# Attention score matmuls issued in pairs: the static order's cost model and the tensor engine's wait for free score banks

A Trainium2 kernel in raw Bass, reviewed for correctness before it was run.

## The reference

~~~python
import numpy as np
import jax
import jax.numpy as jnp
def _softmax(x, axis=-1):
    return jax.nn.softmax(x, axis=axis)
def _gelu(x):
    return jax.nn.gelu(x, approximate=True)
def _silu(x):
    return jax.nn.silu(x)
def _sigmoid(x):
    return jax.nn.sigmoid(x)
def _layernorm(x, axis=-1, eps=1e-05):
    m = jnp.mean(x, axis=axis, keepdims=True)
    v = jnp.var(x, axis=axis, keepdims=True)
    return (x - m) / jnp.sqrt(v + eps)
def _scatter_add(tgt, idx, src, axis=0):
    return tgt.at[idx].add(src)
def _segment_sum(src, seg, n):
    return jax.ops.segment_sum(src, seg, n)
kernel_name = 'mk_hybrid_d1_jaxref_r4_5baa11'
def setup_inputs(seed: int=0):
    np.random.seed(seed)
    _w = jnp.asarray
    def _L0_attn_a_setup():
        import jax, jax.numpy as jnp
        import numpy as np
        LN_EPS = 1e-05
        def _s4_block(x, Wi, bi, Wf, bf, Wo, bo, Ws, bs, gamma, beta):
            i = jax.nn.sigmoid(jnp.einsum('bsd,de->bse', x, Wi) + bi)
            f = jax.nn.sigmoid(jnp.einsum('bsd,de->bse', x, Wf) + bf)
            o = jax.nn.sigmoid(jnp.einsum('bsd,de->bse', x, Wo) + bo)
            s = jnp.tanh(jnp.einsum('bsd,de->bse', x, Ws) + bs)
            def step(h, fis):
                f_t, i_t, s_t = fis
                h = f_t * h + i_t * s_t
                return (h, h)
            B, S, D = x.shape
            h0 = jnp.zeros((B, D), x.dtype)
            fT = jnp.swapaxes(f, 0, 1)
            iT = jnp.swapaxes(i, 0, 1)
            sT = jnp.swapaxes(s, 0, 1)
            _, hT = jax.lax.scan(step, h0, (fT, iT, sT))
            h = jnp.swapaxes(hT, 0, 1)
            y = o * h
            z = x + y
            mu = jnp.mean(z, axis=-1, keepdims=True)
            var = jnp.var(z, axis=-1, keepdims=True)
            return (z - mu) * jax.lax.rsqrt(var + LN_EPS) * gamma + beta
        key = jax.random.key(seed)
        ks = jax.random.split(key, 11)
        B, S, D = (8, 512, 256)
        scale = 1.0 / np.sqrt(D)
        x = jax.random.normal(ks[0], (B, S, D), dtype=jnp.float32)
        def lin(k):
            kw, kb = jax.random.split(k)
            W = jax.random.uniform(kw, (D, D), jnp.float32, -scale, scale)
            b = jax.random.uniform(kb, (D,), jnp.float32, -scale, scale)
            return (W, b)
        Wi, bi = lin(ks[1])
        Wf, bf = lin(ks[2])
        Wo, bo = lin(ks[3])
        Ws, bs = lin(ks[4])
        gamma = jnp.ones((D,), jnp.float32)
        beta = jnp.zeros((D,), jnp.float32)
        return {'x': x, 'Wi': Wi, 'bi': bi, 'Wf': Wf, 'bf': bf, 'Wo': Wo, 'bo': bo, 'Ws': Ws, 'bs': bs, 'gamma': gamma, 'beta': beta}
    _L0_attn_a_in = _L0_attn_a_setup()
    def _L0_attn_b_setup():
        import jax, jax.numpy as jnp
        import numpy as np
        import math
        B, T, D = (2, 1024, 256)
        H = 16
        HEAD_DIM = D // H
        CHUNK = 64
        def chunked_attention(q, k, v, chunk_size, scale):
            Bq, Hq, Tq, hd = q.shape
            S = k.shape[2]
            nc = Tq // chunk_size
            q_chunks = q.reshape(Bq, Hq, nc, chunk_size, hd).transpose(2, 0, 1, 3, 4)
            starts = jnp.arange(nc, dtype=jnp.int32) * chunk_size
            k_pos = jnp.arange(S)
            def body(carry, xs):
                qc, start = xs
                scores = jnp.einsum('bhqd,bhkd->bhqk', qc, k) * scale
                q_pos = start + jnp.arange(chunk_size)
                causal_mask = k_pos[None, :] > q_pos[:, None]
                scores = jnp.where(causal_mask[None, None], -jnp.inf, scores)
                m = jnp.max(scores, axis=-1, keepdims=True)
                m = jnp.where(jnp.isinf(m), jnp.zeros_like(m), m)
                p = jax.nn.softmax(scores - m, axis=-1)
                oc = jnp.einsum('bhqk,bhkd->bhqd', p, v)
                return (carry, oc)
            _, outs = jax.lax.scan(body, None, (q_chunks, starts))
            return outs.transpose(1, 2, 0, 3, 4).reshape(Bq, Hq, Tq, hd)
        key = jax.random.key(seed)
        ks = jax.random.split(key, 9)
        s = 1.0 / math.sqrt(D)
        return {'x': jax.random.normal(ks[0], (B, T, D), dtype=jnp.float32), 'Wq': jax.random.normal(ks[1], (D, D), dtype=jnp.float32) * s, 'bq': jax.random.normal(ks[2], (D,), dtype=jnp.float32) * 0.01, 'Wk': jax.random.normal(ks[3], (D, D), dtype=jnp.float32) * s, 'bk': jax.random.normal(ks[4], (D,), dtype=jnp.float32) * 0.01, 'Wv': jax.random.normal(ks[5], (D, D), dtype=jnp.float32) * s, 'bv': jax.random.normal(ks[6], (D,), dtype=jnp.float32) * 0.01, 'Wo': jax.random.normal(ks[7], (D, D), dtype=jnp.float32) * s, 'bo': jax.random.normal(ks[8], (D,), dtype=jnp.float32) * 0.01}
    _L0_attn_b_in = _L0_attn_b_setup()
    def _L0_ffn_setup():
        import jax, jax.numpy as jnp
        import numpy as np
        DIM = 256
        def _reference_tuple_inner(x, W_r, W_k, W_v, mu_r, mu_k):
            B, T, C = x.shape
            x_prev = jnp.concatenate([jnp.zeros((B, 1, C), x.dtype), x[:, :-1, :]], axis=1)
            xr = mu_r * x + (1.0 - mu_r) * x_prev
            xk = mu_k * x + (1.0 - mu_k) * x_prev
            r = jax.nn.sigmoid(jnp.einsum('btc,dc->btd', xr, W_r))
            k = jnp.einsum('btc,dc->btd', xk, W_k)
            k_act = jnp.square(jax.nn.relu(k))
            out = r * jnp.einsum('btc,dc->btd', k_act, W_v)
            new_state = x[:, -1, :]
            return (out, new_state)
        key = jax.random.key(seed)
        ks = jax.random.split(key, 6)
        B, T, C = (8, 512, DIM)
        x = jax.random.normal(ks[0], (B, T, C), dtype=jnp.float32)
        s = 1.0 / np.sqrt(C)
        W_r = jax.random.uniform(ks[1], (C, C), jnp.float32, -s, s)
        W_k = jax.random.uniform(ks[2], (C, C), jnp.float32, -s, s)
        W_v = jax.random.uniform(ks[3], (C, C), jnp.float32, -s, s)
        mu_r = jax.random.uniform(ks[4], (C,), jnp.float32)
        mu_k = jax.random.uniform(ks[5], (C,), jnp.float32)
        return {'x': x, 'W_r': W_r, 'W_k': W_k, 'W_v': W_v, 'mu_r': mu_r, 'mu_k': mu_k}
    _L0_ffn_in = _L0_ffn_setup()
    _d = {'L0_attn_a_x': _L0_attn_a_in['x'], 'L0_attn_a_Wi': _L0_attn_a_in['Wi'], 'L0_attn_a_bi': _L0_attn_a_in['bi'], 'L0_attn_a_Wf': _L0_attn_a_in['Wf'], 'L0_attn_a_bf': _L0_attn_a_in['bf'], 'L0_attn_a_Wo': _L0_attn_a_in['Wo'], 'L0_attn_a_bo': _L0_attn_a_in['bo'], 'L0_attn_a_Ws': _L0_attn_a_in['Ws'], 'L0_attn_a_bs': _L0_attn_a_in['bs'], 'L0_attn_a_gamma': _L0_attn_a_in['gamma'], 'L0_attn_a_beta': _L0_attn_a_in['beta'], 'L0_attn_b_Wq': _L0_attn_b_in['Wq'], 'L0_attn_b_bq': _L0_attn_b_in['bq'], 'L0_attn_b_Wk': _L0_attn_b_in['Wk'], 'L0_attn_b_bk': _L0_attn_b_in['bk'], 'L0_attn_b_Wv': _L0_attn_b_in['Wv'], 'L0_attn_b_bv': _L0_attn_b_in['bv'], 'L0_attn_b_Wo': _L0_attn_b_in['Wo'], 'L0_attn_b_bo': _L0_attn_b_in['bo'], 'L0_ffn_W_r': _L0_ffn_in['W_r'], 'L0_ffn_W_k': _L0_ffn_in['W_k'], 'L0_ffn_W_v': _L0_ffn_in['W_v'], 'L0_ffn_mu_r': _L0_ffn_in['mu_r'], 'L0_ffn_mu_k': _L0_ffn_in['mu_k']}
    _x0 = _d['L0_attn_a_x']
    _d['L0_attn_a_x'] = jax.random.normal(jax.random.fold_in(jax.random.key(seed), 1), (1, 4096, 256), dtype=_x0.dtype)
    del _x0
    return _d
def reference(L0_attn_a_x, L0_attn_a_Wi, L0_attn_a_bi, L0_attn_a_Wf, L0_attn_a_bf, L0_attn_a_Wo, L0_attn_a_bo, L0_attn_a_Ws, L0_attn_a_bs, L0_attn_a_gamma, L0_attn_a_beta, L0_attn_b_Wq, L0_attn_b_bq, L0_attn_b_Wk, L0_attn_b_bk, L0_attn_b_Wv, L0_attn_b_bv, L0_attn_b_Wo, L0_attn_b_bo, L0_ffn_W_r, L0_ffn_W_k, L0_ffn_W_v, L0_ffn_mu_r, L0_ffn_mu_k):
    def _L0_attn_a_ref(x, Wi, bi, Wf, bf, Wo, bo, Ws, bs, gamma, beta):
        import jax, jax.numpy as jnp
        import numpy as np
        LN_EPS = 1e-05
        def _s4_block(x, Wi, bi, Wf, bf, Wo, bo, Ws, bs, gamma, beta):
            i = jax.nn.sigmoid(jnp.einsum('bsd,de->bse', x, Wi) + bi)
            f = jax.nn.sigmoid(jnp.einsum('bsd,de->bse', x, Wf) + bf)
            o = jax.nn.sigmoid(jnp.einsum('bsd,de->bse', x, Wo) + bo)
            s = jnp.tanh(jnp.einsum('bsd,de->bse', x, Ws) + bs)
            def step(h, fis):
                f_t, i_t, s_t = fis
                h = f_t * h + i_t * s_t
                return (h, h)
            B, S, D = x.shape
            h0 = jnp.zeros((B, D), x.dtype)
            fT = jnp.swapaxes(f, 0, 1)
            iT = jnp.swapaxes(i, 0, 1)
            sT = jnp.swapaxes(s, 0, 1)
            _, hT = jax.lax.scan(step, h0, (fT, iT, sT))
            h = jnp.swapaxes(hT, 0, 1)
            y = o * h
            z = x + y
            mu = jnp.mean(z, axis=-1, keepdims=True)
            var = jnp.var(z, axis=-1, keepdims=True)
            return (z - mu) * jax.lax.rsqrt(var + LN_EPS) * gamma + beta
        return _s4_block(x, Wi, bi, Wf, bf, Wo, bo, Ws, bs, gamma, beta)
    def _L0_attn_b_ref(x, Wq, bq, Wk, bk, Wv, bv, Wo, bo):
        import jax, jax.numpy as jnp
        import numpy as np
        import math
        B, T, D = (2, 1024, 256)
        H = 16
        HEAD_DIM = D // H
        CHUNK = 64
        def chunked_attention(q, k, v, chunk_size, scale):
            Bq, Hq, Tq, hd = q.shape
            S = k.shape[2]
            nc = Tq // chunk_size
            q_chunks = q.reshape(Bq, Hq, nc, chunk_size, hd).transpose(2, 0, 1, 3, 4)
            starts = jnp.arange(nc, dtype=jnp.int32) * chunk_size
            k_pos = jnp.arange(S)
            def body(carry, xs):
                qc, start = xs
                scores = jnp.einsum('bhqd,bhkd->bhqk', qc, k) * scale
                q_pos = start + jnp.arange(chunk_size)
                causal_mask = k_pos[None, :] > q_pos[:, None]
                scores = jnp.where(causal_mask[None, None], -jnp.inf, scores)
                m = jnp.max(scores, axis=-1, keepdims=True)
                m = jnp.where(jnp.isinf(m), jnp.zeros_like(m), m)
                p = jax.nn.softmax(scores - m, axis=-1)
                oc = jnp.einsum('bhqk,bhkd->bhqd', p, v)
                return (carry, oc)
            _, outs = jax.lax.scan(body, None, (q_chunks, starts))
            return outs.transpose(1, 2, 0, 3, 4).reshape(Bq, Hq, Tq, hd)
        Bx, Tx, Dx = x.shape
        scale = 1.0 / math.sqrt(HEAD_DIM)
        def proj(W, b):
            y = x @ W.T + b
            return y.reshape(Bx, Tx, H, HEAD_DIM).transpose(0, 2, 1, 3)
        q = proj(Wq, bq)
        k = proj(Wk, bk)
        v = proj(Wv, bv)
        out = chunked_attention(q, k, v, CHUNK, scale)
        out = out.transpose(0, 2, 1, 3).reshape(Bx, Tx, Dx)
        return out @ Wo.T + bo
    def _L0_ffn_ref(x, W_r, W_k, W_v, mu_r, mu_k):
        import jax, jax.numpy as jnp
        import numpy as np
        DIM = 256
        def _reference_tuple_inner(x, W_r, W_k, W_v, mu_r, mu_k):
            B, T, C = x.shape
            x_prev = jnp.concatenate([jnp.zeros((B, 1, C), x.dtype), x[:, :-1, :]], axis=1)
            xr = mu_r * x + (1.0 - mu_r) * x_prev
            xk = mu_k * x + (1.0 - mu_k) * x_prev
            r = jax.nn.sigmoid(jnp.einsum('btc,dc->btd', xr, W_r))
            k = jnp.einsum('btc,dc->btd', xk, W_k)
            k_act = jnp.square(jax.nn.relu(k))
            out = r * jnp.einsum('btc,dc->btd', k_act, W_v)
            new_state = x[:, -1, :]
            return (out, new_state)
        return _reference_tuple_inner(x, W_r, W_k, W_v, mu_r, mu_k)[0]
    x = L0_attn_a_x
    x = x + _L0_attn_a_ref(_layernorm(x, axis=-1), L0_attn_a_Wi, L0_attn_a_bi, L0_attn_a_Wf, L0_attn_a_bf, L0_attn_a_Wo, L0_attn_a_bo, L0_attn_a_Ws, L0_attn_a_bs, L0_attn_a_gamma, L0_attn_a_beta)
    x = x + _L0_ffn_ref(_layernorm(x, axis=-1), L0_ffn_W_r, L0_ffn_W_k, L0_ffn_W_v, L0_ffn_mu_r, L0_ffn_mu_k)
    x = x + _L0_attn_b_ref(_layernorm(x, axis=-1), L0_attn_b_Wq, L0_attn_b_bq, L0_attn_b_Wk, L0_attn_b_bk, L0_attn_b_Wv, L0_attn_b_bv, L0_attn_b_Wo, L0_attn_b_bo)
    x = x + _L0_ffn_ref(_layernorm(x, axis=-1), L0_ffn_W_r, L0_ffn_W_k, L0_ffn_W_v, L0_ffn_mu_r, L0_ffn_mu_k)
    return x
_drawn_inputs = setup_inputs
def setup_inputs(seed=0):
    import zlib
    import numpy as np
    out = dict(_drawn_inputs(seed))
    spreads = {'L0_attn_a_gamma': (1.0, 0.2), 'L0_attn_a_beta': (0.0, 0.1)}
    factors = {'L0_attn_a_Wi': 2.963,
     'L0_attn_a_bi': 42.079,
     'L0_attn_a_Wf': 4.962,
     'L0_attn_a_bf': 51.506,
     'L0_attn_a_Wo': 2.991,
     'L0_attn_a_bo': 43.478,
     'L0_attn_a_bs': 6.723,
     'L0_attn_b_bq': 64.0,
     'L0_attn_b_bk': 64.0,
     'L0_attn_b_bv': 8.0,
     'L0_attn_b_bo': 8.0,
     'L0_ffn_W_r': 3.223,
     'L0_ffn_mu_r': 6.54}
    for name, (base, spread) in spreads.items():
        noise = np.random.default_rng([zlib.crc32(name.encode()), seed]).standard_normal(out[name].shape)
        drawn = base * np.exp(spread * noise) if base else spread * noise
        out[name] = jnp.asarray(drawn.astype(out[name].dtype))
    for name, factor in factors.items():
        out[name] = (out[name] * factor).astype(out[name].dtype)
    return out
~~~

## The kernel before

This version passed the check below.

Parts that the change does not touch are left out, as marked.

~~~python
from contextlib import ExitStack
import numpy as np
import concourse.bass as bass
from concourse import mybir
F32 = mybir.dt.float32
BF16 = mybir.dt.bfloat16
F16 = mybir.dt.float16
I32 = mybir.dt.int32
ALU = mybir.AluOpType
ACT = mybir.ActivationFunctionType
AX = mybir.AxisListType
P = 128
TOKENS, DIM = 4096, 256
CHUNK = 512
CHUNKS = TOKENS // CHUNK
TT = CHUNK // P
CT = DIM // P
HEADS, HD = 16, 16
HG = 4
GROUPS = HEADS // HG
EPS = 1e-5
SCALE = HD ** -0.5
MASKED = -1e30
SLOT = CT * CHUNK
Q_PARTS = (0, 0, 1)
K_PARTS = (0, 1, 0)
PAIRS = HG // 2
HALF = P // 2
SCORE_ROWS = HD * len(Q_PARTS)
MAX_ROWS = 2
STACK = SCORE_ROWS + MAX_ROWS
QK_SCALE = 2.0 ** 6
ROW_UNIT = 2.0 ** 15
TOP = 2.0 ** 13
EXPONENT = 0x7F800000
VW = HD + 1
SHIFT_AHEAD = 1
SEEN, FREED = 230, 150
MASKING = 900
PLACING = 3500
WORTH = 500
RANK = ["scores", "pv", "max"]
Q_RING = 4
SPAN = 512
AHEAD = 16 * SPAN
STEPS = [(g, c if g % 2 == 0 else CHUNKS - 1 - c) for g in range(GROUPS) for c in range(CHUNKS)]
def first_jobs():
    order = []
    for t in range(CHUNKS + 2):
        for name, c in (("yT", t - 1), ("r", t - 2), ("k", t - 2), ("x1T", t), ("kv", t - 2), ("f", t), ("i", t),
                        ("s", t), ("o", t), ("bound", t), ("x3T", t - 2), ("x2T", t - 1), ("q", t - 2), ("kk", t - 2),
                        ("v", t - 2)):
            if 0 <= c < (1 if name == "bound" else CHUNKS):
                order.append((name, c))
    return order
def last_jobs():
    order = []
    for t in range(CHUNKS + 2):
        for name, c in (("x4T", t - 1), ("aT", t), ("kv", t - 2), ("proj", t), ("r", t - 1), ("k", t - 1)):
            if 0 <= c < CHUNKS:
                order.append((name, c))
    return order
def attention_order():
    def pe_ns(n):
        return 3 + n / 2.4
    def act_ns(n):
        return 50 + n / 1.2
    def dve_ns(n):
        return 64 + n / 0.96
    maxima = []
    for s, (g, c) in enumerate(STEPS):
        for qt in range(TT):
            for u in range(PAIRS):
                keys = (c * TT + qt + 1) * P
                for a in range(0, keys, SPAN):
                    maxima.append((s, qt, u, a, min(a + SPAN, keys)))
    widths = [2 * (m[4] - m[3]) for m in maxima]
    upto = [sum(1 for m in maxima if m[0] <= s) for s in range(len(STEPS))]
    work = [sum(widths[:n]) for n in upto]
    tiles = [(s, j) for s, (g, c) in enumerate(STEPS) for j in range(TT * (c + 1))]
    order = []
    pe = act = dve = 0.0
    slot_free, bank_free = [0.0, 0.0], [0.0, 0.0, 0.0]
    shift_at, placed_at, exp_at, copied_at = {}, {}, {}, {}
    jobs = scored = summed = made = 0
    made_work = 0
    shifted = outs = 0
    def job(cost):
        nonlocal pe, jobs
        pe = max(pe, slot_free[jobs % 2]) + cost
        jobs += 1
        return pe + SEEN
    while summed < len(tiles) or outs < len(STEPS):
        s_now = tiles[scored // HG][0] if scored < HG * len(tiles) else len(STEPS) - 1
        can = {}
        if made < upto[min(s_now + Q_RING - 1, len(STEPS) - 1)]:
            can["max"] = slot_free[jobs % 2]
        if shifted < len(STEPS) and made >= upto[shifted] and shifted <= s_now + SHIFT_AHEAD:
            can["shift"] = max(slot_free[jobs % 2], shift_at[shifted] + FREED)
        if scored < HG * len(tiles) and tiles[scored // HG][0] in placed_at:
            if scored // HG < summed + 3:
                can["scores"] = max(bank_free[scored % 3], placed_at[tiles[scored // HG][0]])
        if summed < len(tiles) and scored >= HG * (summed + 1):
            s, j = tiles[summed]
            can["pv"] = exp_at[summed] + FREED
            if j == 0 and s:
                can["pv"] = max(can["pv"], copied_at[s - 1] + FREED)
        if outs in copied_at:
            can["out"] = max(slot_free[jobs % 2], copied_at[outs] + FREED)
        s, j = tiles[min(scored // HG, len(tiles) - 1)]
        whole = TT * (STEPS[s][1] + 1)
        after = min(s + 1, len(STEPS) - 1)
        due = work[s] + (work[after] - work[s]) * (j + 1) / whole + AHEAD
        late = made_work < due
        rank = ["shift", "out"] + (["max", "pv", "scores"] if late else RANK)
        ready = [k for k in rank if k in can and can[k] <= pe]
        kind = ready[0] if ready else min((k for k in rank if k in can), key=lambda k: can[k])
        if kind == "pv" and late and "max" in can and can["max"] <= pe + WORTH:
            kind = "scores" if "scores" in ready else "max"
        if kind == "max":
            m = maxima[made]
            seen = job(pe_ns(widths[made] // 2) + 60)
            dve = max(dve, seen) + dve_ns(widths[made])
            slot_free[(jobs - 1) % 2] = dve + FREED
            order.append(("max", *m))
            made_work += widths[made]
            made += 1
            if made in upto:
                dve += 1500
                shift_at[upto.index(made)] = dve
        elif kind == "shift":
            pe = max(pe, can["shift"])
            seen = job(240)
            act = max(act, seen) + act_ns(CHUNK)
            slot_free[(jobs - 1) % 2] = act + FREED
            placed_at[shifted] = act + PLACING
            order.append(("shift", shifted))
            shifted += 1
        elif kind == "scores":
            s, j = tiles[scored // HG]
            n = CHUNK - max(0, j - STEPS[s][1] * TT) * P
            pe = max(pe, can["scores"]) + pe_ns(n) / 2
            order.append(("scores", s, j, scored // HG, scored % HG))
            act = max(act, pe + SEEN) + act_ns(n)
            bank_free[scored % 3] = act + FREED
            exp_at[scored // HG] = act + (MASKING if n < CHUNK or j == STEPS[s][1] * TT else 0)
            scored += 1
        elif kind == "pv":
            s, j = tiles[summed]
            n = CHUNK - max(0, j - STEPS[s][1] * TT) * P
            pe = max(pe, can["pv"]) + 4 * pe_ns(n)
            order.append(("pv", summed))
            summed += 1
            if j == TT * (STEPS[s][1] + 1) - 1:
                act = max(act, pe + SEEN) + act_ns(CHUNK)
                copied_at[s] = act
        else:
            pe = max(pe, can["out"])
            seen = job(4 * 56)
            dve = max(dve, seen) + 700
            slot_free[(jobs - 1) % 2] = dve + FREED
            order.append(("out", outs))
            outs += 1
    return order
def build(nc, x, Wi, bi, Wf, bf, Wo_gate, bo_gate, Ws, bs, gamma, beta, WqT, bq, WkT, bk, WvT, bv, WoT, bo,
          WrT, WkfT, WvfT, mu_r, mu_k, out):
    with ExitStack() as ctx:
        def sb(name, shape, dt=F32):
            return ctx.enter_context(nc.sbuf_tensor(name, shape, dt))
        def sem(name):
            return ctx.enter_context(nc.semaphore(name))
        weights = {n: sb("w_" + n, [P, CT, DIM]) for n in
                   ("f", "i", "s", "o", "r", "k", "v", "aq", "ak", "av", "ao")}
        gamma_b, beta_b, bv_b, bo_b = (sb(n, [P, DIM]) for n in ("gamma_b", "beta_b", "bv_b", "bo_b"))
        cols = sb("cols", [P, 10, CT])
        COL = {n: k for k, n in enumerate(("f", "i", "s", "o", "aq", "ak", "mu_r", "mu_k", "om_r", "om_k"))}
        ident = sb("ident", [P, P])
        ident_b = sb("ident_b", [P, P], BF16)
        mask_b = sb("mask_b", [P, P], BF16)
        v_aug = sb("v_aug", [P, TOKENS // P, HEADS, VW])
        q_stack = sb("q_stack", [P, Q_RING, PAIRS, CHUNK], F16)
        unit_rows = sb("unit_rows", [MAX_ROWS, CHUNK], F16)
        shift_rows = sb("shift_rows", [HG * MAX_ROWS, 2, CHUNK], F16)
        ones = sb("ones", [P, P])
        ident_h = sb("ident_h", [P, P], F16)
        bound = sb("bound", [P, 4])
        bound_pow = sb("bound_pow", [P, 4])
        bound_exp = sb("bound_exp", [P, 4])
        qk_scale = sb("qk_scale", [P, 2])
        stats = sb("stats", [P, TT, 6])
        mean_var = sb("mean_var", [P, 2, TT, 2])
        var_eps = sb("var_eps", [P, 2, TT])
        rstd = sb("rstd", [P, 2, TT])
        minus_half = sb("minus_half", [P, TT])
        span_max = sb("span_max", [P, 2, TT * HG, TOKENS // SPAN])
        neg_max = sb("neg_max", [P, TT * HG])
        shift_parts = sb("shift_parts", [P, 2, TT * HG, MAX_ROWS], F16)
        inv_sum = sb("inv_sum", [P, 2, TT, HG])
        BLK = TT * DIM
        arena = sb("arena", [P, 31 * BLK + 8])
        def blk(n, k=1):
            return arena[:, n * BLK:(n + k) * BLK]
        def tok(n):
            return blk(n).rearrange("p (t d) -> p t d", t=TT)
        def chan(n):
            return blk(n).rearrange("p (k t) -> p k t", k=CT)
        a_x = [tok(n) for n in (0, 1, 2)]
        a_xn1 = [tok(n) for n in (3, 4)]
        a_x1T = chan(5)
        a_f, a_i, a_s, a_o = (chan(n) for n in (6, 7, 8, 9))
        a_h = [chan(n) for n in (10, 11)]
        a_x1 = [tok(n) for n in (12, 13)]
        a_xn2, a_xn3 = tok(14), tok(15)
        a_xr, a_xk, a_x3T, a_k = (chan(n) for n in (16, 17, 18, 19))
        a_r = tok(20)
        w_squared = blk(21).rearrange("p (w k d) -> p w k d", w=2, k=CT)
        bias_rows = arena[:, 22 * BLK:22 * BLK + 2 * DIM].rearrange("p (w d) -> p w d", w=2)
        a_qp, a_kp = (blk(n).bitcast(F16).rearrange("p (r k t) -> p r k t", r=2, k=CT) for n in (23, 25))
        WT = CHUNK + 1
        a_x2T = [arena[:, 27 * BLK + b * CT * WT:27 * BLK + (b + 1) * CT * WT].rearrange(
            "p (k t) -> p k t", k=CT) for b in range(2)]
        k_stack = blk(0, 8).bitcast(F16).rearrange("p (b u t) -> p b u t", b=2, u=PAIRS)
        probs = blk(16, 6).rearrange("p (b h t) -> p b h t", b=3, h=HG)
        oT = blk(22).rearrange("p (b t) -> p b t", b=2)
        attn = blk(23, 8).rearrange("p (t d) -> p t d", d=DIM)
        c_x = [tok(n) for n in (0, 1, 2, 3)]
        c_aT, c_xr, c_xk, c_k = (chan(n) for n in (4, 5, 6, 7))
        c_r, c_xn4 = tok(8), tok(9)
        c_x4T = [arena[:, 10 * BLK + b * CT * WT:10 * BLK + (b + 1) * CT * WT].rearrange(
            "p (k t) -> p k t", k=CT) for b in range(2)]
        psum = ctx.enter_context(nc.psum_tensor("psum", [P, 4 * SLOT], F32))
        def slot(n):
            return psum[:, n * SLOT:(n + 1) * SLOT]
        def slot_chan(n):
            return slot(n).rearrange("p (k t) -> p k t", k=CT)
        def slot_tok(n):
            return slot(n).rearrange("p (t d) -> p t d", t=TT)
        SCORE_RING = 3
        score_bank = [psum[:, 2 * SLOT + b * CHUNK:2 * SLOT + (b + 1) * CHUNK] for b in range(SCORE_RING)]
        pv_bank = psum[:, 2 * SLOT + 3 * CHUNK:4 * SLOT]
        q_dram = nc.dram_tensor("q_parts", (2, DIM, TOKENS), F16, kind="Internal").ap()
        k_dram = nc.dram_tensor("k_parts", (2, DIM, TOKENS), F16, kind="Internal").ap()
        x2_dram = nc.dram_tensor("x2_rows", (TOKENS, DIM), F32, kind="Internal").ap()
        gates_loaded, rest_loaded = sem("gates_loaded"), sem("rest_loaded")
        x_loaded = [sem(f"x_loaded{b}") for b in range(3)]
        consts_ready = sem("consts_ready")
        job_full = sem("job_full")
        z_ready, i_ready, rkv_ready = sem("z_ready"), sem("i_ready"), sem("rkv_ready")
        dve_step, pool_step = sem("dve_step"), sem("pool_step")
        stats_ready, rstd_ready = sem("stats_ready"), sem("rstd_ready")
        xn1_ready, x1T_ready = sem("xn1_ready"), sem("x1T_ready")
        f_ready, s_ready, o_ready = sem("f_ready"), sem("s_ready"), sem("o_ready")
# ... lines 253 to 267 left out
        span_reduced, attn_ready = sem("span_reduced"), sem("attn_ready")
        scored, exp_done, masked, pv_done = sem("scored"), sem("exp_done"), sem("masked"), sem("pv_done")
        shift_ready = sem("shift_ready")
        shift_placed = [sem(f"shift_placed{b}") for b in range(2)]
# ... lines 272 to 280 left out
        FIRST, LAST, ORDER = first_jobs(), last_jobs(), attention_order()
        FIRST_N = {job: n for n, job in enumerate(FIRST)}
        LAST_N = {job: n for n, job in enumerate(LAST)}
        last_tile = []
        for g, c in STEPS:
            last_tile.append((last_tile[-1] if last_tile else 0) + TT * (c + 1))
        def leave(eng):
            eng.drain().then_inc(phase_a_done, 1)
        def load_k(eng, g, b, c0, c1):
            for half in range(2):
                for i, r in enumerate(K_PARTS):
                    ch = (g * HG + half * PAIRS) * HD
                    src = k_dram[r, ch:ch + PAIRS * HD, c0 * CHUNK:c1 * CHUNK]
                    row = HALF * half + HD * i
                    eng.dma_start(k_stack[row:row + HD, g % 2, :, c0 * CHUNK:c1 * CHUNK],
                                 src.rearrange("(u d) t -> d u t", d=HD)).then_inc(k_loaded[b], 16)
        def head_of(i):
            return (i % 2) * PAIRS + i // 2
        def rows(dram, c):
            return dram[c * CHUNK:(c + 1) * CHUNK, :].rearrange("(t p) d -> p t d", p=P)
        @block.sync
        def _(sp):
# ... lines 303 to 311 left out
            def place_units():
                for half in range(2):
                    row = HALF * half + SCORE_ROWS
                    for b in range(2):
                        for u in range(PAIRS):
                            sp.dma_start(
                                k_stack[row:row + MAX_ROWS, b, u].rearrange("p (c t) -> p c t", t=CHUNK),
                                unit_rows[:].rearrange("p (c t) -> p c t", c=1).to_broadcast(
                                    [MAX_ROWS, CHUNKS, CHUNK])).then_inc(unit_placed, 16)
            def place_shift(s):
                sp.wait_ge(shift_copied, s + 1)
# ... lines 323 to 328 left out
            def load_q(s):
                g, c = STEPS[s]
                if s >= Q_RING:
                    sp.wait_ge(scored, HG * last_tile[s - Q_RING])
                for half in range(2):
                    for i, r in enumerate(Q_PARTS):
                        ch = (g * HG + half * PAIRS) * HD
                        src = q_dram[r, ch:ch + PAIRS * HD, c * CHUNK:(c + 1) * CHUNK]
                        row = HALF * half + HD * i
                        sp.dma_start(q_stack[row:row + HD, s % Q_RING],
# ... lines 339 to 352 left out
            for t in range(2, CHUNKS + 2):
# ... lines 354 to 369 left out
                for dram, parts in ((q_dram, a_qp), (k_dram, a_kp)):
                    for r in range(2):
                        sp.dma_start(dram[r, :, c * CHUNK:(c + 1) * CHUNK].rearrange("(k p) t -> p k t", p=P),
                                     parts[:, r]).then_inc(parts_stored, 16)
            leave(sp)
# ... lines 375 to 381 left out
            place_shift(0)
            for s in range(len(STEPS)):
                if s + 1 < len(STEPS):
                    place_shift(s + 1)
                if s + Q_RING < len(STEPS):
                    load_q(s + Q_RING)
            def load_c(c):
                if c >= 4:
                    sp.wait_ge(stored, 16 * (c - 3))
                sp.dma_start(c_x[c % 4], rows(x2_dram, c)).then_inc(c_loaded[c % 4], 16)
            sp.wait_ge(scored, HG * last_tile[-CHUNKS - 1])
            for c in range(4):
                load_c(c)
# ... lines 395 to 401 left out
        def _(pool):
# ... lines 403 to 454 left out
            for item in ORDER:
                if item[0] == "scores" and item[4] == HG - 1:
                    _, s, j, tile, _ = item
                    g, c = STEPS[s]
                    d = j - c * TT
                    if d >= 0:
                        pool.wait_ge(exp_done, HG * (tile + 1))
                        tri = probs[:, tile % 3, :, d * P:(d + 1) * P]
                        nc.gpsimd.affine_select(out=tri, in_=tri, compare_op=ALU.is_ge, fill=0.0, base=0,
# ... lines 464 to 470 left out
        def _(act):
# ... lines 472 to 475 left out
            for t in range(CHUNKS + 2):
# ... lines 477 to 515 left out
                if 0 <= b < CHUNKS:
                    n = take("x2T", b)
                    if b:
                        act.wait_ge(mix_ready, b)
                    act.activation(a_x2T[(b + 1) % 2][:, :, 0:1], slot_chan(n)[:, :, CHUNK - 1:CHUNK], ACT.Copy)
                    act.activation(a_x2T[b % 2][:, :, 1:], slot_chan(n), ACT.Copy).then_inc(x2T_ready, 1)
                if 0 <= c < CHUNKS:
                    if c == 0:
                        act.wait_ge(qk_scaled, 1)
                    else:
                        act.wait_ge(parts_stored, 4 * 16 * c)
                    for name, bias, parts in (("q", "aq", a_qp), ("kk", "ak", a_kp)):
# ... lines 528 to 533 left out
            jobs = 0
            tiles = 0
            for item in ORDER:
                if item[0] == "max":
                    jobs += 1
                elif item[0] == "shift":
                    s = item[1]
                    act.wait_ge(m_full, jobs + 1)
                    if s >= 2:
                        act.wait_ge(shift_placed[s % 2], 16 * HG * (s // 2))
                    act.activation(shift_rows[:, s % 2], slot(jobs % 2)[0:HG * MAX_ROWS, 0:CHUNK],
                                   ACT.Copy).then_inc(shift_copied, 1)
                    jobs += 1
                elif item[0] == "scores":
                    _, s, j, tile, i = item
                    g, c = STEPS[s]
                    q0 = max(0, j - c * TT) * P
                    if tiles == 0:
                        act.wait_ge(phase_a_done, 5)
                    act.wait_ge(scored, tiles + 1)
                    if c == (0 if g % 2 == 0 else CHUNKS - 1) and j == 0 and i == 0 and 1 <= g < GROUPS - 1:
                        load_k(act, g + 1, (g + 1) % 2, 0, CHUNKS)
                    if i == 0 and tile >= 3:
                        act.wait_ge(pv_done, tile - 2)
                    act.activation(probs[:, tile % 3, head_of(i), q0:], score_bank[tiles % SCORE_RING][:, q0:],
                                   ACT.Exp, scale=SCALE / QK_SCALE).then_inc(exp_done, 1)
                    tiles += 1
                elif item[0] == "pv" and item[1] + 1 in last_tile:
                    s = last_tile.index(item[1] + 1)
                    act.wait_ge(pv_done, item[1] + 1)
# ... lines 564 to 570 left out
            for t in range(CHUNKS + 2):
                b = t - 1
                if 0 <= b < CHUNKS:
                    n = c_take("x4T", b)
                    if b:
                        act.wait_ge(c_mix, b)
                    act.activation(c_x4T[(b + 1) % 2][:, :, 0:1], slot_chan(n)[:, :, CHUNK - 1:CHUNK], ACT.Copy)
                    act.activation(c_x4T[b % 2][:, :, 1:], slot_chan(n), ACT.Copy).then_inc(x4T_ready, 1)
                if t < CHUNKS:
# ... lines 580 to 591 left out
        def _(dve):
# ... lines 593 to 616 left out
            def mix(x_shifted, xr, xk, ready):
# ... lines 618 to 622 left out
                for dst, om in ((xr, "om_r"), (xk, "om_k")):
                    for k in range(CT):
                        ins = nc.vector.scalar_tensor_tensor(
                            out=dst[:, k], in0=x_shifted[:, k, 0:CHUNK], scalar=cols[:, COL[om], k:k + 1],
                            in1=dst[:, k], op0=ALU.mult, op1=ALU.add)
                ins.then_inc(ready, 1)
# ... lines 629 to 667 left out
            for t in range(CHUNKS + 2):
# ... lines 669 to 693 left out
                if a < CHUNKS:
                    dve.wait_ge(f_ready, a + 1)
                    dve.wait_ge(is_ready, a + 1)
                    for k in range(CT):
                        before = a_h[(a + 1) % 2][:, k, CHUNK - 1:CHUNK] if a else 0.0
                        ins = nc.vector.tensor_tensor_scan(a_h[a % 2][:, k], a_f[:, k], a_i[:, k], before,
                                                           ALU.mult, ALU.add)
# ... lines 701 to 732 left out
            for item in ORDER:
                if item[0] == "max":
# ... lines 735 to 741 left out
                    reduced += 1
                    if qt == TT - 1 and u == PAIRS - 1 and k1 == (STEPS[s][1] + 1) * CHUNK:
                        dve.wait_ge(span_reduced, reduced)
                        spans = (k1 + SPAN - 1) // SPAN
# ... lines 746 to 754 left out
                elif item[0] == "out":
                    s = item[1]
                    g, c = STEPS[s]
                    if s == 0:
                        dve.wait_ge(phase_a_done, 5)
                        dve.wait_ge(parts_stored, 4 * 16 * CHUNKS)
                    dve.wait_ge(m_full, jobs + 1)
                    o = slot(jobs % 2)[:, 0:CHUNK].rearrange("p (t h d) -> p t h d", t=TT, h=HG)
                    settle(nc.vector.reciprocal(inv_sum[:, s % 2], o[:, :, :, HD]))
                    nc.vector.tensor_tensor(
# ... lines 765 to 795 left out
        def _(pe):
            FIRST_READ = {"yT": z_ready, "r": r_ready, "k": relu_ready, "x1T": x1T_ready, "kv": rkv_ready,
                          "f": f_ready, "i": i_ready, "s": s_ready, "o": o_ready, "x3T": x3T_ready,
                          "x2T": x2T_ready, "q": part1_ready, "kk": part1_ready, "v": v_ready, "bound": bound_read}
            LAST_READ = {"x4T": x4T_ready, "aT": aT_ready, "kv": c_rkv, "proj": c_x3, "r": c_r_ready,
# ... lines 801 to 825 left out
            for m, (name, c) in enumerate(FIRST):
# ... lines 827 to 830 left out
                        for k in range(CT):
                            ins = nc.tensor.transpose(slot_tok(n)[:, j, k * P:(k + 1) * P],
                                                      a_o[:, k, j * P:(j + 1) * P], ident[:])
                elif name == "r":
                    pe.wait_ge(mix_ready, c + 1)
                    if c == 0:
                        pe.wait_ge(rest_loaded, 16 * 17)
                    ins = tokens_out(n, weights["r"], a_xr)
                elif name == "k":
                    ins = channels_out(n, weights["k"], a_xk)
                elif name == "x1T":
                    pe.wait_ge(xn1_ready, c + 1)
                    ins = to_channels(n, a_xn1[c % 2])
                elif name == "kv":
                    pe.wait_ge(k2_ready, c + 1)
                    ins = tokens_out(n, weights["v"], a_k)
                elif name in ("f", "i", "s", "o"):
                    if name == "f":
                        pe.wait_ge(x1T_ready, c + 1)
                        pe.wait_ge(gates_loaded, 16 * 8)
                    ins = channels_out(n, weights[name], a_x1T)
                elif name == "bound":
                    pe.wait_ge(consts_ready, 5)
                    pe.wait_ge(w_squared_ready, 1)
                    for w in range(2):
                        for k in range(CT):
                            ins = nc.tensor.matmul(slot(n)[:, w * CHUNK:w * CHUNK + DIM], ones[:], w_squared[:, w, k],
                                                   start=(k == 0), stop=(k == CT - 1))
                elif name == "x3T":
                    pe.wait_ge(xn3_ready, c + 1)
                    ins = to_channels(n, a_xn3)
                elif name == "x2T":
                    pe.wait_ge(xn2_ready, c + 1)
                    ins = to_channels(n, a_xn2)
                elif name == "q":
                    pe.wait_ge(x3T_ready, c + 1)
                    if c == 0:
                        pe.wait_ge(qk_scaled, 1)
                    ins = channels_out(n, weights["aq"], a_x3T)
                elif name == "kk":
                    ins = channels_out(n, weights["ak"], a_x3T)
                elif name == "v":
                    ins = tokens_out(n, weights["av"], a_x3T)
                ins.then_inc(job_full, 1)
            leave(pe)
            pe.wait_ge(part1_ready, 2 * CHUNKS)
            pe.wait_ge(v_ready, CHUNKS)
            scores = 0
            q_seen, k_seen = -1, -1
            reads = []
            spans_sent = 0
            def claim_m(read, value):
                if len(reads) >= 2:
                    pe.wait_ge(*reads[-2])
                reads.append((read, value))
                return (len(reads) - 1) % 2
            for item in ORDER:
                if item[0] == "max":
                    _, s, qt, u, k0, k1 = item
                    g, c = STEPS[s]
                    spans_sent += 1
                    n = claim_m(span_reduced, spans_sent)
                    if s != q_seen:
                        q_seen = s
                        pe.wait_ge(q_loaded[s % Q_RING], 16 * 2 * len(Q_PARTS) * (s // Q_RING + 1))
                    if (g, c) != k_seen:
                        k_seen = (g, c)
                        if g == 0:
                            b = {0: 0, CHUNKS - 1: 1}.get(c, 3)
                            pe.wait_ge(k_loaded[b], 16 * 2 * len(K_PARTS))
                        elif g == 1:
                            pe.wait_ge(k_loaded[2], 16 * 2 * len(K_PARTS))
                        else:
                            pe.wait_ge(k_loaded[g % 2], 16 * 2 * len(K_PARTS) * 2)
                    ends = k1 == (c * TT + qt + 1) * P
                    for half in range(2):
                        row = HALF * half
                        ins = nc.tensor.matmul(slot_chan(n)[:, half, 0:k1 - k0],
                                               q_stack[row:row + SCORE_ROWS, s % Q_RING, u, qt * P:(qt + 1) * P],
                                               k_stack[row:row + SCORE_ROWS, g % 2, u, k0:k1],
                                               start=True, stop=not ends)
                    if ends:
                        for half in range(2):
                            ins = nc.tensor.matmul(slot_chan(n)[:, half, k1 - P - k0:k1 - k0], ident_b[:], mask_b[:],
                                                   start=False, stop=True)
                    ins.then_inc(m_full, 1)
                elif item[0] == "shift":
                    s = item[1]
                    n = claim_m(shift_copied, s + 1)
                    pe.wait_ge(shift_ready, s + 1)
                    for qt in range(TT):
                        ins = nc.tensor.matmul(
                            slot(n)[0:HG * MAX_ROWS, qt * P:(qt + 1) * P],
                            shift_parts[:, s % 2, qt * HG:(qt + 1) * HG, :].rearrange("p h r -> p (h r)"),
                            ident_h[:], start=True, stop=True)
                    ins.then_inc(m_full, 1)
                elif item[0] == "scores":
                    _, s, j, tile, i = item
                    g, c = STEPS[s]
                    q0 = max(0, j - c * TT) * P
                    row, u = HALF * (i % 2), i // 2
                    if j == 0 and i == 0:
                        pe.wait_ge(shift_placed[s % 2], 16 * HG * (s // 2 + 1))
                        if s == 0:
                            pe.wait_ge(unit_placed, 16 * 4 * PAIRS)
                    if scores >= SCORE_RING:
                        pe.wait_ge(exp_done, scores - SCORE_RING + 1)
                    nc.tensor.matmul(score_bank[scores % SCORE_RING][:, q0:],
                                     k_stack[row:row + STACK, g % 2, u, j * P:(j + 1) * P],
                                     q_stack[row:row + STACK, s % Q_RING, u, q0:], start=True, stop=True).then_inc(scored, 1)
                    scores += 1
                elif item[0] == "pv":
                    tile = item[1]
                    s = next(k for k, e in enumerate(last_tile) if tile < e)
                    g, c = STEPS[s]
                    j = tile - (last_tile[s] - TT * (c + 1))
                    d = j - c * TT
                    if d >= 0:
                        pe.wait_ge(masked, s * TT + d + 1)
                    else:
                        pe.wait_ge(exp_done, HG * (tile + 1))
                    if j == 0:
                        if s == 0:
                            pe.wait_ge(pv_cleared, 1)
                        else:
                            pe.wait_ge(o_copied, s)
                    q0 = max(0, d) * P
                    for h in range(HG):
                        ins = nc.tensor.matmul(pv_bank[32 * h:32 * h + VW, q0:], v_aug[:, j, g * HG + h, :],
                                               probs[:, tile % 3, h, q0:], start=(j == 0),
                                               stop=(j == TT * (c + 1) - 1))
                    ins.then_inc(pv_done, 1)
                elif item[0] == "out":
                    s = item[1]
                    n = claim_m(attn_ready, s + 1)
                    pe.wait_ge(o_copied, s + 1)
                    for qt in range(TT):
                        ins = nc.tensor.transpose(slot(n)[:, qt * P:(qt + 1) * P],
                                                  oT[:, s % 2, qt * P:(qt + 1) * P], ident[:])
                    ins.then_inc(m_full, 1)
            pe.wait_ge(attn_ready, len(STEPS))
            for m, (name, c) in enumerate(LAST):
                n = claim(m, LAST, LAST_READ)
                if name == "x4T":
                    pe.wait_ge(xn4_ready, c + 1)
                    ins = to_channels(n, c_xn4)
                elif name == "aT":
                    ins = to_channels(n, attn[:, c * TT:(c + 1) * TT, :])
                elif name == "kv":
                    pe.wait_ge(c_k2, c + 1)
                    ins = tokens_out(n, weights["v"], c_k)
                elif name == "proj":
                    pe.wait_ge(aT_ready, c + 1)
                    ins = tokens_out(n, weights["ao"], c_aT)
                elif name == "r":
                    pe.wait_ge(c_mix, c + 1)
                    ins = tokens_out(n, weights["r"], c_xr)
                elif name == "k":
                    ins = channels_out(n, weights["k"], c_xk)
                ins.then_inc(c_full, 1)
_INS = ["x", "Wi", "bi", "Wf", "bf", "Wo_gate", "bo_gate", "Ws", "bs", "gamma", "beta", "WqT", "bq", "WkT", "bk",
        "WvT", "bv", "WoT", "bo", "WrT", "WkfT", "WvfT", "mu_r", "mu_k"]
def kernel(L0_attn_a_x, L0_attn_a_Wi, L0_attn_a_bi, L0_attn_a_Wf, L0_attn_a_bf, L0_attn_a_Wo, L0_attn_a_bo,
           L0_attn_a_Ws, L0_attn_a_bs, L0_attn_a_gamma, L0_attn_a_beta, L0_attn_b_Wq, L0_attn_b_bq, L0_attn_b_Wk,
           L0_attn_b_bk, L0_attn_b_Wv, L0_attn_b_bv, L0_attn_b_Wo, L0_attn_b_bo, L0_ffn_W_r, L0_ffn_W_k,
           L0_ffn_W_v, L0_ffn_mu_r, L0_ffn_mu_k):
    from concourse import bacc
    from concourse.bass_utils import run_bass_kernel_spmd
    given = [L0_attn_a_x.reshape(TOKENS, DIM), L0_attn_a_Wi, L0_attn_a_bi, L0_attn_a_Wf, L0_attn_a_bf,
             L0_attn_a_Wo, L0_attn_a_bo, L0_attn_a_Ws, L0_attn_a_bs, L0_attn_a_gamma, L0_attn_a_beta,
             L0_attn_b_Wq.T, L0_attn_b_bq, L0_attn_b_Wk.T, L0_attn_b_bk, L0_attn_b_Wv.T, L0_attn_b_bv,
             L0_attn_b_Wo.T, L0_attn_b_bo, L0_ffn_W_r.T, L0_ffn_W_k.T, L0_ffn_W_v.T, L0_ffn_mu_r, L0_ffn_mu_k]
    nc = bacc.Bacc("TRN2", target_bir_lowering=False, num_devices=1)
    arrays, args = {}, []
    for name, a in zip(_INS, given):
        a = np.ascontiguousarray(a)
        arrays[f"in_{name}"] = a
        args.append(nc.dram_tensor(f"in_{name}", a.shape, mybir.dt.from_np(a.dtype), kind="ExternalInput").ap())
    out = nc.dram_tensor("out", (TOKENS, DIM), F32, kind="ExternalOutput").ap()
    build(nc, *args, out)
    result = run_bass_kernel_spmd(nc, [arrays], core_ids=[0])
    return result.results[0]["out"].reshape(1, TOKENS, DIM)
~~~

## The change

The change issues the score matmuls of the two partition halves back to back, so that the upper-row and lower-row tiles of the array can run at the same time. The order generator emits two "scores" entries at once. It does so only when both of the next two banks of the three-bank ring are free, and charges the tensor engine one matmul time for the pair. On the tensor engine, one wait before the even member covers both banks, so nothing separates the two matmuls.

~~~diff
--- before.py
+++ after.py
@@ -98,9 +98,10 @@
         if shifted < len(STEPS) and made >= upto[shifted] and shifted <= s_now + SHIFT_AHEAD:
             can["shift"] = max(slot_free[jobs % 2], shift_at[shifted] + FREED)
         if scored < HG * len(tiles) and tiles[scored // HG][0] in placed_at:
             if scored // HG < summed + 3:
-                can["scores"] = max(bank_free[scored % 3], placed_at[tiles[scored // HG][0]])
+                can["scores"] = max(bank_free[scored % 3], bank_free[(scored + 1) % 3],
+                                    placed_at[tiles[scored // HG][0]])
         if summed < len(tiles) and scored >= HG * (summed + 1):
             s, j = tiles[summed]
             can["pv"] = exp_at[summed] + FREED
             if j == 0 and s:
@@ -138,14 +139,15 @@
             shifted += 1
         elif kind == "scores":
             s, j = tiles[scored // HG]
             n = CHUNK - max(0, j - STEPS[s][1] * TT) * P
-            pe = max(pe, can["scores"]) + pe_ns(n) / 2
-            order.append(("scores", s, j, scored // HG, scored % HG))
-            act = max(act, pe + SEEN) + act_ns(n)
-            bank_free[scored % 3] = act + FREED
-            exp_at[scored // HG] = act + (MASKING if n < CHUNK or j == STEPS[s][1] * TT else 0)
-            scored += 1
+            pe = max(pe, can["scores"]) + pe_ns(n)
+            for _ in range(2):
+                order.append(("scores", s, j, scored // HG, scored % HG))
+                act = max(act, pe + SEEN) + act_ns(n)
+                bank_free[scored % 3] = act + FREED
+                exp_at[scored // HG] = act + (MASKING if n < CHUNK or j == STEPS[s][1] * TT else 0)
+                scored += 1
         elif kind == "pv":
             s, j = tiles[summed]
             n = CHUNK - max(0, j - STEPS[s][1] * TT) * P
             pe = max(pe, can["pv"]) + 4 * pe_ns(n)
@@ -932,10 +934,10 @@
                     if j == 0 and i == 0:
                         pe.wait_ge(shift_placed[s % 2], 16 * HG * (s // 2 + 1))
                         if s == 0:
                             pe.wait_ge(unit_placed, 16 * 4 * PAIRS)
-                    if scores >= SCORE_RING:
-                        pe.wait_ge(exp_done, scores - SCORE_RING + 1)
+                    if i % 2 == 0 and scores + 1 >= SCORE_RING:
+                        pe.wait_ge(exp_done, scores - SCORE_RING + 2)
                     nc.tensor.matmul(score_bank[scores % SCORE_RING][:, q0:],
                                      k_stack[row:row + STACK, g % 2, u, j * P:(j + 1) * P],
                                      q_stack[row:row + STACK, s % Q_RING, u, q0:], start=True, stop=True).then_inc(scored, 1)
                     scores += 1
~~~

## The check

The check is the build for the chip, then a run in the instruction-level simulator with its race detector on. The run must end, and the outputs must be finite and agree with the reference within bounds. The ways it can end:

A. it passes
B. a data race: two accesses to the same memory (SBUF, PSUM or DRAM) that nothing orders, a PSUM bank conflict among them
C. a semaphore race: a wait that different increments can meet, or an increment or clear that is not ordered with a wait and can change what the wait sees
D. deadlock or hang: instructions wait on each other for ever, whether the build finds the cycle, the simulator stops, or the run times out
E. NaN or inf turns up in an output or on the way
F. wrong values: finite, but they differ from the reference by more than the check allows
G. a read of memory that was never written or still holds another tile's data, or an access out of bounds
H. the build refuses the kernel: no space, an operand or instruction that the hardware rules do not allow, or a check of the builder such as low-precision accumulation
I. the chip stops the program with an error

## The review, before the run

**Score banks (greatest risk).** PE writes `score_bank[scores % SCORE_RING]` and ACT reads it in the Exp, which increments `exp_done` once per head. Score n reuses the bank of score n-3, so it needs `exp_done >= n-2`.
- The new wait runs when `i % 2 == 0` and asks for `scores - SCORE_RING + 2`, which is n-1. The even member needs n-2. The odd member n+1 needs (n+1)-2 = n-1. Both are covered.
- First trips: n=0 needs no `exp_done` wait, since banks 0 and 1 hold no earlier score. At n=2 the guard `scores + 1 >= SCORE_RING` holds and the wait is for 1. Bank 2 holds no earlier score, and bank 0 needs Exp 0, which is that 1. At n=4 the wait is for 3. Bank 1 needs Exp 1 and bank 2 needs Exp 2, so 3 is right.
- `scores` equals `HG * tile + i` with HG = 4, so even `i` always means even `scores`, and a pair never crosses a tile.
- Against the old code, the odd member has the same bound as before and the even member a stricter one. No ordering is lost.

**PSUM conflict.** The pair writes banks n%3 and (n+1)%3 while ACT may still read (n-1)%3, the third bank. Each is a full 512-fp32 bank. The two row tiles (rows 0..49 and 64..113) therefore never write one bank together, which the Trainium skill's PSUM page names as an error. `pv_bank` and the two job slots are other banks.

**Signal to ACT.** Each matmul still increments `scored`, and ACT waits for `tiles + 1`. Tensor matmuls complete in program order, so the count identifies the bank. The old code also issued scores with no blocking wait between them at the start.

**Stricter wait and deadlock.** PE now waits for Exp n-2 before the pair. That score is earlier in `ORDER`. Before that Exp, ACT needs only `phase_a_done` (before its first Exp), `scored`, `pv_done` of tile-3, and earlier shift and copy items. `scored // HG < summed + 3` places pv of tile-3 before the scores of the tile. No wait points forward.

**Order generator.** `scored` moves by two from 0, and the total `HG * len(tiles)` is even, so the loop does not overrun. `bank_free`, `exp_at` and `act` are updated per member inside the loop. `can["scores"]` changes only a time, not a condition, so an empty `can` is no likelier than before.

**New interleaving (least trust).** Some orders rest on timing preference, not on a condition.
- SP runs `place_shift(s + 1)` before `load_q(s + Q_RING)`, so shift s+1 must precede any max of step s+4 in `ORDER`. A max of step s+4 needs `s_now >= s+1`, while shift s+1 is allowed from `s_now = s` and stands first in `rank`.
- Shift s-2 should precede the last max of step s, because `shift_parts` has two halves. Its delay is 1500 + 150 ns, against at least eight max jobs of about 1.1 us per step.
- Out s-2 should precede the final pv of step s, because `oT` has two halves. It ranks second and wins ties for a job slot.
- The tightest place is steps 13 to 16 (c = 2, 1, 0, 0). When `s_now` becomes 13, shift 14 wins the tie for the next slot before any max of step 16 can be chosen.

**Other users of ORDER.** Pool keys on `item[4] == HG - 1`, the `load_k` trigger on j == 0 and i == 0, and the shift and unit waits on i == 0. All entries keep their content and relative order within a tile. Total `scored` and `exp_done` counts are unchanged.

**Reads, shapes, numerics.** Operands, slices, `start`/`stop` flags, the `q0` offsets, scale and masks are untouched. The odd member reads `k_stack` and `q_stack` rows already covered by the waits before the tile's first score.

Chances: A 94%, B 1.5%, C 0.5%, D 3%, E 0.2%, F 0.3%, G 0.2%, H 0.2%, I 0.1%.

Forecast: A

## The result

The version passed the check. It also gave the right result on a Trainium2 chip.

## Which parts matter

Each of these was run through the same check:

- the change without its part at lines 102 to 102 (from `can["scores"] = max(bank_free[scored % 3], placed_at[tiles[scored // H`) of the kernel before: passed the check
- the change without its part at lines 142 to 147 (from `pe = max(pe, can["scores"]) + pe_ns(n) / 2`) of the kernel before: passed the check
- the change without its part at lines 936 to 937 (from `if scores >= SCORE_RING:`) of the kernel before: passed the check

## Why

**The bank ring.** PE writes `score_bank[scores % SCORE_RING]` and ACT reads it in the Exp that ends with `.then_inc(exp_done, 1)`. With three banks, score n reuses the bank of score n-3, so it needs `exp_done` at n-2. The new line `pe.wait_ge(exp_done, scores - SCORE_RING + 2)` runs before the even member and asks for n-1. That is exactly what the odd member n+1 needs, and one more than the even member needs.

The guard `scores + 1 >= SCORE_RING` fits the first trips. At n=0 banks 0 and 1 hold no earlier score. At n=2 the wait is for 1, which is Exp 0, and score 3 is about to reuse bank 0.

**Parity.** `scores` equals `HG * tile + i` and HG is 4. An even `i` therefore always means an even `scores`, and both members of a pair lie in one tile. The generator starts `scored` at 0, adds two each time, and ends at `HG * len(tiles)`.

**Different banks inside a pair.** The two members write banks n % 3 and (n+1) % 3, and of the earlier scores' banks ACT may still be reading only (n-1) % 3. The Trainium skill's PSUM page says that two row tiles writing one bank and quadrant together raise an error. Consecutive entries of a three-bank ring never do that.

**No cycle.** In PE's stream the waiter stands just before score n. The holder is ACT's Exp n-2. Both engines walk the same `ORDER`, and that score entry comes two score entries earlier. ACT's `act.wait_ge(scored, tiles + 1)` for it is met by a matmul that PE issues before reaching the wait. Before that Exp ACT may also wait for `pv_done` of tile-3, which `scored // HG < summed + 3` places earlier in `ORDER`. So, by these waits, PE waits for something that does not need score n.

**What the partial runs show.** Each of the three parts was taken out alone, and each variant passed.
- Without the new wait, the old per-score wait still protects every bank, with pairs in the order.
- Without the paired emission, the even wait still covers the odd member even if other entries fall between the two.
- Without the changed `can["scores"]`, the model's estimate of a start time differs, and the emitted order may differ with it; no wait in the engine code does.

None of the three is needed alone for correctness. The code points to scheduling as their purpose: the pair is charged one matmul time, and no wait separates its members.

**Small slips that would have broken it (not run).**
- Keeping `+ 1` under the `i % 2 == 0` guard would leave the odd member free to overwrite the bank of score n-2 during its Exp.
- Keeping the guard `scores >= SCORE_RING` with the even test would skip the wait at n=2, and score 3 would reach bank 0 with no wait on `exp_done` ordering it after Exp 0.
- Asking for `+ 4` would need Exp n before score n is issued, and PE and ACT would wait for each other.

**Not settled.** Some orders rest on modelled times rather than on a condition, for example a shift going out before its half of `shift_parts` is refilled two steps later. The passing runs cover the orders they produced. They do not show that every cost setting gives a safe order. No timing is shown, so the gain from pairing is open.

## On a chip

The check counts a PSUM bank conflict among its races, but whether it judges two score matmuls on different row groups, really in flight together, is not shown. The skill's PSUM and TensorE pages describe both the overlap and the same-bank error, and the code puts the two in different banks. Here the version was also run on a Trainium2 chip and gave the right result, but no timing is shown.

## The review in hindsight

The forecast was right. The deciding step was the one that compared need and wait with numbers: "The even member needs n-2. The odd member n+1 needs (n+1)-2 = n-1. Both are covered." It was followed by the trips n=0, 2 and 4 and by the parity of `scores`. The remark that "the odd member has the same bound as before and the even member a stricter one" fits the run in which the old wait was put back and passed.

One estimate was loose. "at least eight max jobs of about 1.1 us per step" takes the cost of a full span. In a step with c = 0 the eight jobs have widths 256, 512, 768 and 1024, two of each. By `dve_ns` they add up to about 5.8 us, or 0.73 us each. That still far exceeds the 1.65 us delay, so the conclusion stands.

Deadlock had the largest share after a pass, 3%, and the review gave its least trust to the orders that rest on modelled times.

## What to carry to other kernels

When one wait replaces a wait per instruction over a ring, work out the count that the last covered instruction needs, and check that the guard's first trip is early enough for it. Check that the group size divides the loop so the covered instructions stay together, and that the count asked for is reached by work earlier in the shared order. When row tiles may overlap, confirm that they write different PSUM banks.
